# A change to a kernel

A Trainium2 kernel in raw Bass. Each change is traced through the code before it is run; then its result is given, and at the end why.

## The inputs

From the reference program:

~~~python
kernel_name = 'mk_vit_tower_cls_d2_tok_img768_r4_a4e19a'
~~~

The reference program's inputs, by name, type and shape:

~~~text
x: float32 [16, 3, 128, 128]
cls_tok: float32 [1, 1, 192]
L0_tok_ln1_g: float32 [768]
L0_tok_ln1_b: float32 [768]
L0_tok_W: float32 [768, 192]
L0_tok_b: float32 [192]
L0_tok_ln2_g: float32 [192]
L0_tok_ln2_b: float32 [192]
L0_attn_Wq: float32 [192, 192]
L0_attn_Wk: float32 [192, 192]
L0_attn_Wv: float32 [192, 192]
L0_attn_Wo: float32 [192, 192]
L0_ffn_attn_q: float32 [4, 192, 768]
L0_ffn_attn_k: float32 [4, 192, 768]
L0_ffn_attn_v: float32 [4, 192, 768]
L0_ffn_attn_o: float32 [4, 768, 192]
L0_ffn_ffn_wi: float32 [4, 192, 768]
L0_ffn_ffn_wo: float32 [4, 768, 192]
L0_ffn_ln1: float32 [4, 192]
L0_ffn_ln2: float32 [4, 192]
L0_ffn_ln_f: float32 [192]
L0_ffn_rel_emb: float32 [32, 12]
L0_ffn_gate_w: float32 [2, 192, 8]
L0_ffn_moe_w1: float32 [2, 8, 192, 768]
L0_ffn_moe_w2: float32 [2, 8, 768, 192]
L1_attn_sc_token: float32 [1, 196, 192]
L1_attn_W_qkv: float32 [192, 576]
L1_attn_W_proj: float32 [192, 192]
L1_attn_b_proj: float32 [192]
L1_ffn_w_fc_sh: float32 [192, 192]
L1_ffn_w_proj_sh: float32 [192, 192]
L1_ffn_w1: float32 [8, 192, 192]
L1_ffn_w2: float32 [8, 192, 192]
L1_ffn_router_w: float32 [8, 192]
L1_ffn_balance_bias: float32 [8]
~~~

## The kernel

This version passes the check below. Parts that the changes do not touch are left out, as marked.

~~~python
import numpy as np
import concourse.bass as bass
from concourse import mybir
from contextlib import ExitStack
F32 = mybir.dt.float32
U32 = mybir.dt.uint32
ALU = mybir.AluOpType
ACT = mybir.ActivationFunctionType
AX = mybir.AxisListType
ds = bass.ds
IMAGES, SIDE, PATCH, COLORS = 16, 8, 16, 3
D, DP = 192, 96
N = SIDE * SIDE + 1
GI = 4
G = IMAGES // GI
T = GI * N
HEADS, DH, DK = 12, 16, 64
F = 768
FC = F // 128
E = 8
SC = 196
SCH = SC // 2
HB = 6
NBUCKETS, MAX_DISTANCE = 32, 128
def bucket_one_hot():
    rel = np.arange(N - 1, -N, -1)
    nb, exact = NBUCKETS // 2, NBUCKETS // 4
    n = np.abs(rel)
    scale = np.float32(np.log(MAX_DISTANCE / exact))
    large = exact + (np.log(np.maximum(n, 1).astype(np.float32) / np.float32(exact)) / scale
                     * np.float32(nb - exact)).astype(np.int32)
    bucket = (rel > 0) * nb + np.where(n < exact, n, np.minimum(large, nb - 1))
    return (np.arange(NBUCKETS)[:, None] == bucket[None, :]).astype(np.float32)
class Count:
    LEAD = 4
    def __init__(self, sem, per):
        self.sem, self.per = sem, per
    def at(self, step, n):
        return (step + self.LEAD) * self.per + n
def vit_tower(nc, a, out):
    ctx = ExitStack()
    with ctx:
        def sb(name, shape, dt=F32):
            return ctx.enter_context(nc.sbuf_tensor(name, shape, dt))
        def ps(name, shape):
            return ctx.enter_context(nc.psum_tensor(name, shape, F32))
        counts = {}
        def count(name, engine, per=1):
            c = Count(ctx.enter_context(nc.semaphore(name)), per)
            counts.setdefault(engine, []).append(c)
            return c
        def sem(name):
            return ctx.enter_context(nc.semaphore(name))
        hT = sb("hT", [DP, 2, IMAGES * N])
        uT = sb("uT", [DP, 2, IMAGES * N])
# ... lines 56 to 73 left out
        P = sb("P", [128, GI, HEADS * N])
        PT = sb("PT", [128, 2, HEADS * N])
# ... lines 76 to 85 left out
        slots = sb("slots", [128, 4])
# ... lines 87 to 101 left out
        def part(p, *shape):
            n = int(np.prod(shape))
            x = moe[0:p, at[0]:at[0] + n]
            at[0] += n
            assert at[0] <= E * (2 * F + FC * D)
            names = "abcd"[:len(shape)]
            return x.rearrange(f"p ({' '.join(names)}) -> p {' '.join(names)}",
                               **dict(zip(names, shape))) if len(shape) > 1 else x
        X = part(128, COLORS * PATCH, SIDE * PATCH)
# ... lines 111 to 129 left out
        tv = part(DP, 2, D)
# ... lines 131 to 135 left out
        lv = part(DP, 2, D)
# ... lines 137 to 141 left out
        PL = part(N, 2, HEADS, N + SC)
# ... lines 143 to 146 left out
        q3 = qT[:, 0:3, :]
        lsq = hid[0:DP, :, :, :].rearrange("p a j t -> p (a j) t")[:, 0:2 * G, :].rearrange("p (g c) t -> p g c t", c=2)
        lrn = hid[0:DP, 1, 2:2 + G, :]
        kz = hid[:, :, :, :].rearrange("p a (b j) t -> p (a b) j t", b=2)
        va = v[:, :, 0:4 * 64].rearrange("p i (a x) -> p i a x", a=4)
# ... lines 152 to 157 left out
        xg = xn1
        pq = ps("pq", [128, 4, 512])
        pa = [pq[:, 0, :], pq[:, 1, :]]
        pb = [pq[:, 2, :], pq[:, 3, :]]
        py = ps("py", [128, 2, 512])
        pnc = ps("pnc", [128, 2, 512])
        pn, pc = pnc[:, 0, :], pnc[:, 1, :]
        spread = [pn, pc]
        pv_small = pnc[0:N, :, :].rearrange("p b x -> p (b x)")
        ctx_at = 256
        JOBS = [("q", j) for j in range(FC)] + [("k", j) for j in range(FC)]
# ... lines 169 to 175 left out
        def place(h, starts):
            return h % starts * (HEADS // starts) + h // starts
        def by_dve(job):
            return job[0] in "so" or (job[0] == "pt" and job[2] == 1)
        NJ = len(JOBS)
        NJD = sum(by_dve(j) for j in JOBS)
# ... lines 182 to 184 left out
        def bank(k):
            return pq[:, (k - A2) % 4, :] if k >= A2 else pa[k % 2]
# ... lines 187 to 199 left out
        l_sd = count("l_sd", "scalar")
        l_inv = count("l_inv", "vector")
        l_done = count("l_done", "vector")
# ... lines 203 to 217 left out
        t_bev = sem("t_bev")
        a_xg = count("a_xg", "vector")
        a_qk = count("a_qk", "tensor", 6)
        a_qkv = count("a_qkv", "scalar", 6 + GI)
        a_v = count("a_v", "tensor", GI)
        a_s = count("a_s", "tensor", GI)
        a_sqr = count("a_sqr", "scalar", GI)
# ... lines 225 to 231 left out
        a_res = count("a_res", "vector")
# ... lines 233 to 270 left out
        b_xg = count("b_xg", "vector")
        b_qk = count("b_qk", "tensor", 6)
        b_v = count("b_v", "tensor", GI)
        b_qkv = count("b_qkv", "scalar", 6 + GI)
        b_s = count("b_s", "tensor", HB * GI)
        b_mx = count("b_mx", "vector", HB * GI)
        b_ex = count("b_ex", "scalar", HB * GI)
# ... lines 278 to 285 left out
        b_res = count("b_res", "vector", 2)
# ... lines 287 to 300 left out
        def credits(eng, name):
            for c in counts.get(name, []):
                eng.sem_inc(c.sem, c.LEAD * c.per)
        def wait(eng, c, step, n):
            eng.wait_ge(c.sem, c.at(step, n))
        def grp(x, g):
            return x[:, :, ds(g * T, T)]
        def over(x, n):
            return x.unsqueeze(1).broadcast_to([x.shape[0], n, x.shape[1]])
        def norms_before1(t):
            return n_ms.at(0, 0) + (t * 2 - 1 if not (isinstance(t, int) and t == 0) else 0)
        def norms_before2(t):
            return n_ms.at(0, 0) + t * 2 + 2
        block = ctx.enter_context(nc.Block())
        def columns(eng, column):
            column(0, 0)
            column(1, 1)
            with eng.Fori(1, SIDE // 2 - 1) as it:
                for par in range(2):
                    column(it * 2 + par, par)
            column(SIDE - 2, 0)
            column(SIDE - 1, 1)
# ... lines 323 to 339 left out
        def _(sp):
# ... lines 341 to 365 left out
            def row(name, i):
                return a[name][ds(i, 1), :, :].rearrange("l (c p) n -> p (l c) n", c=2)
            def row128(name, i):
                return a[name][ds(i, 1), :, :].rearrange("l (j p) n -> p (l j) n", p=128)
# ... lines 370 to 389 left out
            for k, w in enumerate((lq, lk)):
                for c in range(2):
                    sp.dma_start(w[:, c, :].rearrange("p (h d) -> p h d", h=HEADS)[:, :, 0:DH],
                                 a["L1_attn_W_qkv"][c * DP:(c + 1) * DP, k * D:(k + 1) * D]
                                 .rearrange("p (h d) -> p h d", h=HEADS)).then_inc(s_lw, 16)
            sp.dma_start(lv, a["L1_attn_W_qkv"][:, 2 * D:3 * D].rearrange("(c p) n -> p c n", c=2)).then_inc(s_lw, 16)
            sp.dma_start(lp, a["L1_attn_W_proj"].rearrange("(c p) n -> p c n", c=2)).then_inc(s_lw, 16)
            sp.dma_start(scT, a["L1_attn_scT"].rearrange("(c p) n -> p c n", c=2)).then_inc(s_lw, 16)
# ... lines 398 to 409 left out
        TW = 16 * 14
        CONSTS = 21
        LW = 16 * (4 + 4 + 2 + 2 * E + 1)
        @block.gpsimd
        def _(pool):
# ... lines 415 to 417 left out
            pool.memset(onec[:, :], 1.0).then_inc(s_const, 1)
            pool.memset(slots[:, :], 0.0).then_inc(s_const, 1)
            pool.memset(P[:, :, :], 0.0).then_inc(s_const, 1)
            pool.memset(PT[:, :, :], 0.0).then_inc(s_const, 1)
# ... lines 422 to 431 left out
            for s in range(4):
                pool.memset(slots[32 * s:32 * s + 32, s:s + 1], 1.0).then_inc(s_const, 1)
            pool.wait_ge(s_const, 18)
            pool.affine_select(out=ident[:, :], in_=ident[:, :], compare_op=ALU.not_equal, fill=1.0,
# ... lines 436 to 440 left out
            def ln_block(k):
                for g in range(G):
                    wait(pool, l_xc, k * G + g, 1)
                    pool.tensor_tensor(lsq[:, g, 0, :], grp(uT, g)[:, 0, :], grp(uT, g)[:, 0, :], ALU.mult).then_inc(l_sq0.sem, 1)
            ln_block(0)
            ln_block(1)
            def n1(t):
                wait(pool, y_used, t - G, 1)
                pool.wait_ge(n_ms.sem, norms_before1(t))
                u = grp(uT, t % G)
                pool.tensor_tensor(sq1[:, :, :], u, u, ALU.mult).then_inc(n_sq.sem, 1)
            def a2(t, g):
                pass
            def a1n2(layer, t, tb, gb, kind):
                if tb is not None:
                    wait(pool, j_dve, tb, NJD)
                    pool.wait_ge(n_ms.sem, norms_before2(tb))
                    pool.tensor_tensor(sqg[:, :, :], grp(uT, gb), grp(uT, gb), ALU.mult).then_inc(n_sq.sem, 1)
                if t is not None:
                    n1(t + 1)
                    def norm(i):
                        wait(pool, p_inv, t, i + 1)
                        pi = P[0:N, i, :].rearrange("p (h k) -> p h k", h=HEADS)
                        pool.tensor_tensor(pi, pi, sm[:, i, :].unsqueeze(2).broadcast_to([N, HEADS, N]),
                                           ALU.mult).then_inc(p_nrm.sem, 1)
                    for i in range(GI):
                        norm(i)
            def b(kind, pair, layer, t, m, g, ta):
                pass
            def first_n1(t):
                if isinstance(t, int):
                    n1(t)
            wait(pool, l_done, 2 * G - 1, 1)
            t5_layers(pool, first_n1, a2, a1n2, b)
            with pool.Fori(0, G) as g:
                wait(pool, y_used, 4 * G - 1, 1)
                wait(pool, f_ms, g - 1, 1)
                pool.tensor_tensor(sqg[:, :, :], grp(uT, g), grp(uT, g), ALU.mult).then_inc(f_sq.sem, 1)
            wait(pool, y_done, 4 * G - 1, 1)
            for w in (lq, lk):
# ... lines 481 to 494 left out
        def _(act):
# ... lines 496 to 500 left out
            def gains(w, par):
                for half in range(2):
                    wait(act, t_tr, w, half + 1)
                    if half == 0:
                        wait(act, t_y, w - 2, 1)
                    for c in range(COLORS):
                        act.activation(xt[:, par, half * 3 + c, :], pa[half][:, c * 128:(c + 1) * 128],
                                       ACT.Identity, scale=gb1[:, 0, half, c:c + 1],
                                       bias=gb1[:, 1, half, c:c + 1]).then_inc(t_ev.sem, 1)
            def column(w, par):
                if not (isinstance(w, int) and w == SIDE - 1):
                    gains(w + 1, 1 - par)
                wait(act, t_ych, w, 3)
                act.activation(rs2[:, par:par + 1], mv2[:, par, 1:2], ACT.Sqrt, bias=eps5[:, :]).then_inc(t_ysd.sem, 1)
            gains(0, 0)
            columns(act, column)
            def ln_block(k):
                for g in range(G):
                    wait(act, l_xc, k * G + g, 1)
                    act.activation(lsq[:, g, 1, :], grp(uT, g)[:, 1, :], ACT.Square).then_inc(l_sq1.sem, 1)
                for g in range(G):
                    wait(act, l_var, k * G + g, 1)
                    act.activation(lrn[:, g, :], pq[0:DP, g, 0:T], ACT.Sqrt, bias=eps5[0:DP, :]).then_inc(l_sd.sem, 1)
            ln_block(0)
            with act.Fori(0, G) as g:
                for j in range(6):
                    wait(act, a_qk, g, j + 1)
                    if j == 0:
                        wait(act, a_s, g - 1, GI)
                    if j < 3:
                        last = act.activation(q3[:, j, :], pa[j % 2][:, 0:T], ACT.Copy)
                    else:
                        for s in range(4):
                            last = act.activation(kz[:, s, j - 3, :], pa[j % 2][:, 0:T], ACT.Copy, scale=slots[:, s:s + 1])
                    last.then_inc(a_qkv.sem, 1)
                for i in range(GI):
                    wait(act, a_v, g, i + 1)
                    act.activation(va[0:N, i, :, 0:3 * DH], pb[i % 2][0:N, 0:D].rearrange("p (a x) -> p a x", a=4),
                                   ACT.Copy).then_inc(a_qkv.sem, 1)
                def square(i):
                    wait(act, a_s, g, i + 1)
                    act.activation(P[0:N, i, :].rearrange("p (b x) -> p b x", b=4), pq[0:N, :, 0:3 * N], ACT.Square,
                                   scale=0.25, bias=onec[0:N, :]).then_inc(a_sqr.sem, 1)
                square(0)
                square(1)
                for i in range(GI):
                    if i + 2 < GI:
                        square(i + 2)
                    wait(act, a_yt, g, i + 1)
                    act.activation(cT[:, :, i * N:(i + 1) * N], pc[0:DP, ctx_at:ctx_at + 2 * N].rearrange("p (c n) -> p c n", c=2),
                                   ACT.Copy).then_inc(a_ct.sem, 1)
            ln_block(1)
            def n1(t):
                act.wait_ge(n_ms.sem, norms_before1(t) + 1)
                act.activation(rn[:, :], pn[0:DP, 0:T], ACT.Sqrt, bias=eps6[0:DP, :]).then_inc(n_sd.sem, 1)
            def empty(t, job, dst, src, **kw):
                wait(act, j_full, t, job_at[job] + 1)
                act.activation(dst, src, ACT.Copy).then_inc(j_act.sem, 1)
            def a2(t, g):
                for k in range(A2, NJ):
                    job = JOBS[k]
                    if by_dve(job):
                        continue
                    i = job[1]
                    if job[0] == "pt":
                        empty(t, job, PT[0:N, i % 2, 0:HB * N], bank(k)[0:N, 0:HB * N])
                    else:
                        empty(t, job, ctxT[:, :, i * N:(i + 1) * N],
                              bank(k)[:, 0:HB * N].rearrange("p (j n) -> p j n", j=FC))
            def relus(t, ks, kind, m):
                for k in ks:
                    if k == 0:
                        wait(act, y_done, t - 1, 1)
                    wait(act, u_full[kind], m, k + 1)
                    act.activation(hid[:, 0, k, :], pb[k % 2][:, 0:T], ACT.Relu).then_inc(h_act[kind].sem, 1)
            def a1n2(layer, t, tb, gb, kind):
                def projections(k0):
                    for k in range(k0, k0 + FC):
                        empty(t, JOBS[k], (qT if k < FC else kT)[:, k % FC, :], pa[k % 2][:, 0:T])
# ... lines 580 to 595 left out
            def b(kind, pair, layer, t, m, g, ta):
# ... lines 597 to 602 left out
                if kind == 1:
                    wait(act, g_ch, m, 7)
                    act.activation(gw[:, :, 1:2], gw[:, :, 0:1], ACT.Exp).then_inc(g_exp.sem, 1)
                    for e in range(1, E + 1):
                        if e >= 2:
                            wait(act, d_done, m, e - 1)
                        for k in range(FC):
                            wait(act, u_full[1], m, e * FC + k + 1)
                            act.activation(hid[:, e % 2, k, :], pb[k % 2][:, 0:T], ACT.Gelu).then_inc(h_act[1].sem, 1)
            def exp(t, i):
                wait(act, p_sub, t, i + 1)
                act.activation(P[0:N, i, :], P[0:N, i, :], ACT.Exp).then_inc(p_exp.sem, 1)
# ... lines 615 to 617 left out
                wait(act, f_res, g - 1, 1)
                act.activation(rn[:, :], pn[0:DP, 0:T], ACT.Sqrt, bias=eps6[0:DP, :]).then_inc(f_sd.sem, 1)
            ln_block(2)
            for j in range(3):
                act.wait_ge(b_sc, j + 1)
                for s in range(4):
                    last = act.activation(ksc[:, s, j, :], pa[j % 2][:, 0:SC], ACT.Copy, scale=slots[:, s:s + 1])
                last.then_inc(b_scv, 1)
            for j in range(2):
                act.wait_ge(b_sc, 4 + j)
                act.activation(vsc[:, j, :], pb[j % 2][0:SCH, 0:D], ACT.Copy).then_inc(b_scv, 1)
            with act.Fori(0, G) as g:
                for j in range(6):
                    wait(act, b_qk, g, j + 1)
                    if j < 3:
                        last = act.activation(q3[:, j, :], pa[j % 2][:, 0:T], ACT.Copy, scale=DH ** -0.5)
                    else:
                        for s in range(4):
                            last = act.activation(kz[:, s, j - 3, :], pa[j % 2][:, 0:T], ACT.Copy, scale=slots[:, s:s + 1])
                    last.then_inc(b_qkv.sem, 1)
                for i in range(GI):
                    wait(act, b_v, g, i + 1)
                    act.activation(v[0:N, i, 0:D], pb[i % 2][0:N, 0:D], ACT.Copy).then_inc(b_qkv.sem, 1)
                def exps(i, s):
                    wait(act, b_mx, g, HB * i + s + 1)
                    if s == 0:
                        wait(act, b_pt, g, HB * max(0, i - 1))
                    for h in (2 * s, 2 * s + 1):
                        last = act.activation(PL[:, i % 2, h, :], pq[0:N, h % 4, 0:N + SC], ACT.Exp, bias=mx[:, i, h:h + 1],
                                              accum_out=sm[:, i, h:h + 1])
                    last.then_inc(b_ex.sem, 1)
                def empty_ct(i):
                    wait(act, b_yt, g, i + 1)
                    act.activation(cT[:, :, i * N:(i + 1) * N], pc[0:DP, ctx_at:ctx_at + 2 * N].rearrange("p (c n) -> p c n", c=2),
                                   ACT.Copy).then_inc(b_ct.sem, 1)
                for s in range(HB):
                    exps(0, s)
                for i in range(GI + 1):
                    for s in range(HB):
                        if i + 1 < GI:
                            exps(i + 1, s)
                        if s == 3 and i >= 2:
                            empty_ct(i - 2)
                empty_ct(GI - 1)
            ln_block(3)
            with act.Fori(0, G) as g:
                wait(act, r_log, g, 1)
                act.activation(lg[:, :, :].rearrange("p i e -> p (i e)"), pn[0:N, 0:GI * E], ACT.Sigmoid).then_inc(r_sig.sem, 1)
                for e in range(E + 1):
                    wait(act, r_sqr, g, e - 2) if e >= 3 else wait(act, r_sqr, g - 1, E + 1)
                    for k in range(2):
                        wait(act, r_up, g, 2 * e + k + 1)
                        act.activation(mlp[:, e % 3, k, :], pb[k][0:DP, 0:T], ACT.Relu).then_inc(r_act.sem, 1)
        @block.vector
        def _(dve):
            credits(dve, "vector")
            nlink = [0]
            def link(ins, c, step, fixed=False):
                nlink[0] += 1
                ins.then_inc(c.sem, 1)
                wait(dve, c, step, nlink[0])
                if fixed:
                    dve.sem_inc(s_held, 1)
# ... lines 681 to 692 left out
            def normalised(w, par):
                wait(dve, t_tr, w - 2, 2)
                dve.tensor_scalar(xnt[:, par, :].rearrange("p (r q) -> p r q", q=PATCH),
                                  X[:, :, ds(w * PATCH, PATCH)],
                                  mv1[:, ds(w, 1), 0:1].rearrange("p a b -> p (a b)"), rs1[:, ds(w, 1)],
                                  ALU.subtract, ALU.mult).then_inc(t_xn.sem, 1)
            def to_stream(w):
                wait(dve, t_yt, w, 1)
                for c in range(2):
                    last = dve.tensor_scalar(
                        hT[:, c, :].rearrange("p (b n) -> p b n", n=N)[:, :, 1:N]
                        .rearrange("p b (h w) -> p b h w", w=SIDE)[:, :, :, ds(w, 1)]
                        .rearrange("p b h w -> p b (h w)"),
                        pn[0:DP, c * 128:(c + 1) * 128].rearrange("p (b h) -> p b h", b=IMAGES),
                        gb2[:, 0, c:c + 1], gb2[:, 1, c:c + 1], ALU.mult, ALU.add)
                last.then_inc(t_h.sem, 1)
# ... lines 709 to 730 left out
            for s in range(2):
                dve.wait_ge(t_bias, s + 1)
                k0, k1 = s * 33, min(N, (s + 1) * 33)
                for b in range(2):
                    dve.tensor_copy(biasq[:, b * HB * N:(b + 1) * HB * N].rearrange("p (h k) -> p h k", h=HB)[:, :, k0:k1],
                                    pb[s][0:N, 0:(k1 - k0) * HEADS].rearrange("p (k h b) -> p b h k", b=2, h=HB)[:, b]
                                    ).then_inc(t_bev, 1)
            def ln_block(k):
                for g in range(G):
                    wait(dve, l_mean, k * G + g, 1)
                    dve.tensor_tensor(grp(uT, g), grp(hT, g), over(pq[0:DP, g, 0:T], 2), ALU.subtract).then_inc(l_xc.sem, 1)
                for g in range(G):
                    s = k * G + g
                    wait(dve, l_sd, s, 1)
                    dve.reciprocal(lrn[:, g, :], lrn[:, g, :]).then_inc(l_inv.sem, 1)
                    wait(dve, l_inv, s, 1)
                    dve.tensor_tensor(grp(uT, g), grp(uT, g), over(lrn[:, g, :], 2), ALU.mult).then_inc(l_done.sem, 1)
            def own_heads(i, y, n):
                for a0 in range(0, HEADS, n):
                    last = dve.tensor_tensor(
                        yc[:, i % 2, a0 * DH:(a0 + n) * DH].rearrange("p (h d) -> p h d", h=n),
                        y[:, a0 * 64:a0 * 64 + n * (64 + DH)].rearrange("p (h x) -> p h x", x=64 + DH)[:, :, 0:DH],
                        sm[:, i, a0:a0 + n].unsqueeze(2).broadcast_to([N, n, DH]), ALU.mult)
                return last
# ... lines 755 to 757 left out
            with dve.Fori(0, G) as g:
                wait(dve, a_v, g - 1, GI)
                wait(dve, l_done, G - 1, 1)
                dve.tensor_copy(xg[:, :, :], grp(uT, g)).then_inc(a_xg.sem, 1)
                def twice(i):
                    wait(dve, a_sqr, g, i + 1)
                    p = P[0:N, i, :].rearrange("p (h n) -> p h n", h=HEADS)
                    dve.scalar_tensor_tensor(p, p, 1.0, over(tmask, HEADS), ALU.add, ALU.mult).then_inc(a_a.sem, 1)
# ... lines 766 to 778 left out
                wait(dve, a_o, g, 1)
                dve.tensor_tensor(grp(hT, g), grp(hT, g), py[0:DP, :, 0:T], ALU.add).then_inc(a_res.sem, 1)
            wait(dve, a_res, G - 1, 1)
            ln_block(1)
            def norm(dst, which, g, layer, nth, signal):
                dve.wait_ge(n_sd.sem, nth)
                dve.reciprocal(rn[:, :], rn[:, :]).then_inc(n_inv.sem, 1)
                dve.wait_ge(n_inv.sem, nth)
                for c in range(2):
                    last = dve.scalar_tensor_tensor(dst[:, c, :], uT[:, c, ds(g * T, T)],
                                                    lnw[:, ds(layer, 1), which, c],
                                                    rn[:, :], ALU.mult, ALU.mult)
                last.then_inc(signal.sem, 1)
            def n1(t):
                wait(dve, j_full, t - 1, job_at[("v", GI - 1, 1)] + 1)
                norm(xn1, 0, t % G, t // G, norms_before1(t) + 1, n_x1)
            def a2(t, g):
                for i in range(GI):
                    k = job_at[("pt", i, 1)]
                    wait(dve, j_full, t, k + 1)
                    dve.tensor_copy(PT[0:N, i % 2, HB * N:], bank(k)[0:N, 0:HB * N]).then_inc(j_dve.sem, 1)
                n1(t + 1)
                for c in range(2):
                    k = job_at[("o", c)]
                    wait(dve, j_full, t, k + 1)
                    u = uT[:, c, ds(g * T, T)]
                    dve.tensor_tensor(u, u, bank(k)[0:DP, 0:T], ALU.add).then_inc(j_dve.sem, 1)
# ... lines 806 to 811 left out
                    def total(i):
                        wait(dve, p_exp, t, i + 1)
                        dve.reduce_sum(sm[:, i, :], P[0:N, i, :].rearrange("p (h k) -> p h k", h=HEADS), AX.X).then_inc(p_sum.sem, 1)
                        wait(dve, p_sum, t, i + 1)
                        dve.reciprocal(sm[:, i, :], sm[:, i, :]).then_inc(p_inv.sem, 1)
# ... lines 817 to 832 left out
            def first_n1(t):
                if isinstance(t, int):
                    n1(t)
# ... lines 836 to 861 left out
            def top2(link, src):
                for i in range(GI):
                    last = dve.max(top[:, i, :], src[:, i, :])
                link(last, fixed=True)
                for i in range(GI):
                    last = dve.max_index(idx[:, i, :], top[:, i, :], src[:, i, :])
                link(last)
                link(dve.tensor_copy(idf[:, :, :], idx[:, :, :]))
                link(dve.tensor_tensor(m1[:, :, :], iot[:, :, :], idf[:, :, 0:1].broadcast_to([N, GI, E]), ALU.is_equal))
                link(dve.tensor_tensor(m2[:, :, :], iot[:, :, :], idf[:, :, 1:2].broadcast_to([N, GI, E]), ALU.is_equal))
# ... lines 872 to 874 left out
            with dve.Fori(0, G) as g:
# ... lines 876 to 879 left out
                for c in range(2):
                    ins = dve.scalar_tensor_tensor(xg[:, c, :], uT[:, c, ds(g * T, T)], lnf[:, c:c + 1],
                                                   rn[:, :], ALU.mult, ALU.mult)
                    link(ins, f_ch, g)
                dve.tensor_tensor(grp(hT, g), grp(hT, g), xg[:, :, :], ALU.add).then_inc(f_res.sem, 1)
            wait(dve, f_res, G - 1, 1)
            ln_block(2)
            with dve.Fori(0, G) as g:
                wait(dve, b_v, g - 1, GI)
                wait(dve, l_done, 3 * G - 1, 1)
                dve.tensor_copy(xg[:, :, :], grp(uT, g)).then_inc(b_xg.sem, 1)
                def maxima(i, s):
                    wait(dve, b_s, g, HB * i + s + 1)
                    b = 2 * (s % 2)
                    dve.tensor_reduce(mx[:, i, 2 * s:2 * s + 2], pq[0:N, b:b + 2, 0:N + SC], AX.X, ALU.max,
                                      negate=True).then_inc(b_mx.sem, 1)
                for s in range(HB):
                    maxima(0, s)
                def own(i):
                    wait(dve, b_ex, g, HB * (i + 1))
                    dve.reciprocal(sm[:, i, :], sm[:, i, :]).then_inc(b_ri.sem, 1)
                    wait(dve, b_ri, g, i + 1)
                    wait(dve, b_y, g, i + 1)
                    wait(dve, b_yt, g, max(0, i - 1))
                    own_heads(i, pv_small, 4).then_inc(b_yn.sem, 1)
# ... lines 905 to 921 left out
                for c in range(2):
                    h = hT[:, c, ds(g * T, T)]
                    dve.scalar_tensor_tensor(h, py[0:DP, c, 0:T], bpr[:, c:c + 1], h, ALU.add, ALU.add).then_inc(b_res.sem, 1)
            wait(dve, b_res, G - 1, 2)
            ln_block(3)
            with dve.Fori(0, G) as g:
                nlink[0] = 0
                wait(dve, r_dn, g - 1, E + 1)
                wait(dve, l_done, 4 * G - 1, 1)
                dve.tensor_copy(xg[:, :, :], grp(uT, g)).then_inc(r_xg.sem, 1)
                wait(dve, r_sig, g, 1)
                ch = lambda x, **kw: link(x, r_ch, g, **kw)
# ... lines 934 to 944 left out
                for e in range(1, E + 1):
# ... lines 946 to 948 left out
                    if e >= 3:
                        wait(dve, r_dn, g, e - 2)
                    dve.tensor_tensor(h2, hb, over(spread[e % 2][0:DP, 0:T], 2), ALU.mult).then_inc(r_mul.sem, 1)
                wait(dve, r_dn, g, E + 1)
                dve.tensor_tensor(grp(hT, g), grp(hT, g), py[0:DP, :, 0:T], ALU.add).then_inc(r_res.sem, 1)
        @block.tensor
        def _(pe):
            credits(pe, "tensor")
            def mm2(dst, lhs, rhs):
                for c in range(2):
                    last = pe.matmul(dst, lhs(c), rhs(c), start=c == 0, stop=c == 1)
                return last
            pe.wait_ge(s_const, CONSTS)
            pe.wait_ge(s_tw, TW)
            def pixels(w, par):
                wait(pe, t_xn, w, 1)
                for half in range(2):
                    wait(pe, t_ev, w - 1, 3 * half + 3)
                    for c in range(COLORS):
                        k = c * 256 + half * 128
                        last = pe.transpose(pa[half][:, c * 128:(c + 1) * 128], xnt[:, par, k:k + 128], ident[:, :])
                    last.then_inc(t_tr.sem, 1)
            def features(w, par):
                wait(pe, t_yn, w, 1)
                wait(pe, t_h, w - 1, 1)
                for c in range(2):
                    last = pe.transpose(pn[0:DP, c * 128:(c + 1) * 128], ynt[:, par, c * DP:(c + 1) * DP], ident[:, :])
                last.then_inc(t_yt.sem, 1)
            def column(w, par):
                if not (isinstance(w, int) and w == SIDE - 1):
                    pixels(w + 1, 1 - par)
                if not (isinstance(w, int) and w == 0):
                    features(w - 1, 1 - par)
                wait(pe, t_ev, w, 6)
                wait(pe, t_ych, w - 1, 1)
                for j in range(6):
                    last = pe.matmul(pb[0][:, 0:D], xt[:, par, j, :], wtok[:, j // 3, j % 3, :], start=j == 0, stop=j == 5)
                last.then_inc(t_y.sem, 1)
# ... lines 987 to 992 left out
                last = pe.matmul(pb[s][0:N, kk * HEADS:(kk + 1) * HEADS], onehot[:, N - 1 - k:2 * N - 1 - k], rel,
                                 start=True, stop=True)
                if k in (32, N - 1):
                    last.then_inc(t_bias, 1)
            def ln_block(k):
                for g in range(G):
                    mm2(pq[0:DP, g, 0:T], lambda c: ones[:, :], lambda c: grp(hT, g)[:, c, :]).then_inc(l_mean.sem, 1)
                for g in range(G):
                    wait(pe, l_sq0, k * G + g, 1)
                    wait(pe, l_sq1, k * G + g, 1)
                    mm2(pq[0:DP, g, 0:T], lambda c: ones[:, :], lambda c: lsq[:, g, c, :]).then_inc(l_var.sem, 1)
            pe.wait_ge(t_cls, 1)
            pe.wait_ge(t_bev, 4)
            ln_block(0)
            pe.wait_ge(s_aw, 16 * 6)
            pe.wait_ge(t_bev, 4)
            with pe.Fori(0, G) as g:
                wait(pe, a_xg, g, 1)
                for j in range(6):
                    if j < 2:
                        wait(pe, a_sqr, g - 1, GI)
                    else:
                        wait(pe, a_qkv, g, j - 1)
                    w = tq if j < 3 else tk
                    mm2(pa[j % 2][:, 0:T], lambda c: w[:, c, (j % 3) * 128:(j % 3 + 1) * 128],
                        lambda c: xg[:, c, :]).then_inc(a_qk.sem, 1)
                for i in range(GI):
                    if i >= 2:
                        wait(pe, a_qkv, g, 6 + i - 1)
                    mm2(pb[i % 2][0:N, 0:D], lambda c: xg[:, c, i * N:(i + 1) * N], lambda c: tv[:, c, :]).then_inc(a_v.sem, 1)
                wait(pe, a_qkv, g, 6 + GI)
                def scores_of(i):
                    wait(pe, a_sqr, g, i)
                    for h in range(HEADS):
                        last = pe.matmul(pq[0:N, h % 4, h // 4 * N:(h // 4 + 1) * N],
                                         kz[:, h % 4, h // 4, i * N:(i + 1) * N],
                                         q3[:, h // 4, i * N:(i + 1) * N], start=True, stop=True)
                    last.then_inc(a_s.sem, 1)
                def values(i):
                    wait(pe, a_a, g, i + 1)
                    wait(pe, a_yn, g, i)
                    for h in range(HEADS):
                        if h == 512 // 64:
                            wait(pe, a_ct, g, i)
                        last = pe.matmul(pv_small[:, h * 64:(h + 1) * 64], P[:, i, place(h, 4) * N:(place(h, 4) + 1) * N],
                                         va[:, i, h // 3, :], start=True, stop=True)
                    last.then_inc(a_y.sem, 1)
                scores_of(0)
                scores_of(1)
                values(0)
                for i in range(GI):
                    if i + 2 < GI:
                        scores_of(i + 2)
                    wait(pe, a_yn, g, i + 1)
                    wait(pe, a_ct, g, i)
                    for c in range(2):
                        last = pe.transpose(pc[0:DP, ctx_at + c * N:ctx_at + (c + 1) * N], yc[:, i % 2, c * DP:(c + 1) * DP], ident[0:N, 0:N])
                    last.then_inc(a_yt.sem, 1)
                    if i + 1 < GI:
                        values(i + 1)
                wait(pe, a_ct, g, GI)
                wait(pe, a_res, g - 1, 1)
                for o in range(2):
                    last = mm2(py[0:DP, o, 0:T], lambda c: to[:, c, o * DP:(o + 1) * DP], lambda c: cT[:, c, :])
                last.then_inc(a_o.sem, 1)
            wait(pe, a_res, G - 1, 1)
            ln_block(1)
            def n1(t):
                pe.wait_ge(n_sq.sem, norms_before1(t) + 1)
                pe.wait_ge(n_sd.sem, norms_before1(t))
                mm2(pn[0:DP, 0:T], lambda c: ones[:, :], lambda c: sq1[:, c, :]).then_inc(n_ms.sem, 1)
            def bank_free(t, k):
                if A2 + 2 <= k < A2 + 4:
                    return
                step, kk = (t - 1, NJ + k - 2) if k < 2 else (t, k - 4 if k >= A2 + 4 else k - 2)
                mine = by_dve(JOBS[kk])
                n = sum(by_dve(j) == mine for j in JOBS[:kk + 1])
                wait(pe, j_dve if mine else j_act, step, n)
            def a2(t, g):
                for k in range(A2, NJ):
# ... lines 1073 to 1095 left out
            def a1n2(layer, t, tb, gb, kind):
                def projections(w, k0):
                    for j in range(FC):
                        bank_free(t, k0 + j)
                        mm2(pa[(k0 + j) % 2][:, 0:T], lambda c: w[:, c, j * 128:(j + 1) * 128], lambda c: xn1[:, c, :]).then_inc(j_full.sem, 1)
                if t is not None:
                    pe.wait_ge(w_a, (layer + 1) * 4 * 16)
                    wait(pe, n_x1, t, 1)
                    projections(wq, 0)
                if tb is not None:
                    pe.wait_ge(n_sq.sem, norms_before2(tb) + 1)
                    pe.wait_ge(n_sd.sem, norms_before2(tb))
                    mm2(pn[0:DP, 0:T], lambda c: ones[:, :], lambda c: sqg[:, c, :]).then_inc(n_ms.sem, 1)
                if t is not None:
                    projections(wk, FC)
                    for i in range(GI):
                        for s in range(2):
                            k = job_at[("v", i, s)]
                            bank_free(t, k)
                            mm2(pa[k % 2][0:N, 0:F // 2], lambda c: xn1[:, c, i * N:(i + 1) * N],
                                lambda c: wv[:, c, s * F // 2:(s + 1) * F // 2]).then_inc(j_full.sem, 1)
                        scores(t, i)
            def scores(t, i):
                wait(pe, j_act, t, 2 * FC)
                for s in range(2):
                    k = job_at[("s", i, s)]
                    bank_free(t, k)
                    for hh in range(HB):
                        h = 2 * hh + s
                        r = DK * s
                        last = pe.matmul(pa[k % 2][0:N, hh * N:(hh + 1) * N],
                                         qT[r:r + DK, h // 2, i * N:(i + 1) * N],
                                         kT[r:r + DK, h // 2, i * N:(i + 1) * N], start=True, stop=True)
                    last.then_inc(j_full.sem, 1)
            def b(kind, pair, layer, t, m, g, ta):
                def up(e):
                    for k in range(FC):
                        w = wi[:, :, :] if e == 0 else w1[:, e - 1]
                        if e == 0 and k == 0:
                            wait(pe, n_x2, t, 1)
                            pe.wait_ge(w_b, (layer + 1) * 2 * 16)
                        if e or k >= 2:
                            wait(pe, h_act[kind], m, e * FC + k - 1)
                        mm2(pb[k % 2][:, 0:T], lambda c: w[:, c, k * 128:(k + 1) * 128],
                            lambda c: xn2[:, c, :]).then_inc(u_full[kind].sem, 1)
                def down(e, experts):
                    w = wf[:, :, :] if e == 0 else w2[:, e - 1]
                    for o in range(2):
                        for k in range(FC):
                            last = pe.matmul(py[0:DP, o, 0:T], w[:, k, o * DP:(o + 1) * DP], hid[:, e % 2, k, :],
                                             start=e == 0 and k == 0, stop=e == experts and k == FC - 1)
                    return last
# ... lines 1148 to 1168 left out
                def weights(e):
                    pe.matmul(spread[e % 2][:, 0:T], sel[:, e - 1, :], cwT[:, :], start=True, stop=True).then_inc(c_full.sem, 1)
                weights(1)
                for e in range(1, E + 1):
                    if e < E:
                        up(e + 1)
                        weights(e + 1)
                    wait(pe, h_mul, m, 2 * e)
                    last = down(e, E)
                    last.then_inc((d_done if e < E else y_done).sem, 1)
            wait(pe, l_sd, 2 * G - 1, 1)
            t5_layers(pe, n1, a2, a1n2, b)
            with pe.Fori(0, G) as g:
                wait(pe, f_sq, g, 1)
                wait(pe, f_sd, g - 1, 1)
                mm2(pn[0:DP, 0:T], lambda c: ones[:, :], lambda c: sqg[:, c, :]).then_inc(f_ms.sem, 1)
            wait(pe, f_res, G - 1, 1)
            wait(pe, f_sd, G - 1, 1)
            ln_block(2)
            pe.wait_ge(s_lw, LW)
            wait(pe, l_sd, 3 * G - 1, 1)
            for j in range(3):
                if j == 2:
                    pe.wait_ge(b_scv, 1)
                mm2(pa[j % 2][:, 0:SC], lambda c: lk[:, c, j * 128:(j + 1) * 128], lambda c: scT[:, c, :]).then_inc(b_sc, 1)
            for j in range(2):
                mm2(pb[j][0:SCH, 0:D], lambda c: scT[:, c, j * SCH:(j + 1) * SCH], lambda c: lv[:, c, :]).then_inc(b_sc, 1)
            pe.wait_ge(b_scv, 5)
            with pe.Fori(0, G) as g:
                wait(pe, b_xg, g, 1)
                for j in range(6):
                    if j < 2:
                        wait(pe, b_ex, g - 1, HB * GI)
                    else:
                        wait(pe, b_qkv, g, j - 1)
                    w = lq if j < 3 else lk
                    mm2(pa[j % 2][:, 0:T], lambda c: w[:, c, (j % 3) * 128:(j % 3 + 1) * 128],
                        lambda c: xg[:, c, :]).then_inc(b_qk.sem, 1)
                for i in range(GI):
                    if i >= 2:
                        wait(pe, b_qkv, g, 6 + i - 1)
                    mm2(pb[i % 2][0:N, 0:D], lambda c: xg[:, c, i * N:(i + 1) * N], lambda c: lv[:, c, :]).then_inc(b_v.sem, 1)
                wait(pe, b_qkv, g, 6 + GI)
                def two_scores(i, s):
                    if HB * i + s >= 2:
                        wait(pe, b_ex, g, HB * i + s - 1)
                    for h in (2 * s, 2 * s + 1):
                        q = q3[:, h // 4, i * N:(i + 1) * N]
                        pe.matmul(pq[0:N, h % 4, 0:N], q, kz[:, h % 4, h // 4, i * N:(i + 1) * N], start=True, stop=True)
                        last = pe.matmul(pq[0:N, h % 4, N:N + SC], q, ksc[:, h % 4, h // 4, :], start=True, stop=True)
                    last.then_inc(b_s.sem, 1)
                def transpose_ctx(i):
                    wait(pe, b_yn, g, i + 1)
                    wait(pe, b_ct, g, i)
                    for c in range(2):
                        last = pe.transpose(pc[0:DP, ctx_at + c * N:ctx_at + (c + 1) * N], yc[:, i % 2, c * DP:(c + 1) * DP], ident[0:N, 0:N])
                    last.then_inc(b_yt.sem, 1)
                for s in range(HB):
                    two_scores(0, s)
                def transposes(i, s):
                    if s >= 2 or i:
                        wait(pe, b_pe, g, HB * i + s - 1)
                    else:
                        wait(pe, b_res, g - 1, 2)
                    if s < 4:
                        wait(pe, b_ex, g, HB * i + (3 * s + 4) // 2)
                        for k in range(HB):
                            h, j = 3 * s + k // 2, k % 2
                            last = pe.transpose(py[0:SCH, s % 2, k * N:(k + 1) * N],
                                                PL[:, i % 2, h, N + j * SCH:N + (j + 1) * SCH], ident[0:N, 0:N])
                    else:
                        for k in range(HB):
                            last = pe.transpose(py[0:N, s % 2, k * N:(k + 1) * N], PL[:, i % 2, HB * (s - 4) + k, 0:N], ident[0:N, 0:N])
                    last.then_inc(b_pt.sem, 1)
                def two_values(i, s):
# ... lines 1244 to 1270 left out
                last.then_inc(b_o.sem, 1)
            wait(pe, b_res, G - 1, 2)
            ln_block(3)
            wait(pe, l_sd, 4 * G - 1, 1)
            with pe.Fori(0, G) as g:
                wait(pe, r_xg, g, 1)
# ... lines 1277 to 1280 left out
                def up(e):
                    for k in range(2):
                        if e:
                            wait(pe, r_act, g, 2 * e + k - 1)
                        mm2(pb[k][0:DP, 0:T], lambda c: fup[:, e, c, k * DP:(k + 1) * DP],
                            lambda c: xg[:, c, :]).then_inc(r_up.sem, 1)
                def down(e):
                    for o in range(2):
                        for c in range(2):
                            last = pe.matmul(py[0:DP, o, 0:T], fdn[:, e, c, o * DP:(o + 1) * DP], mlp[:, e % 3, 2 + c, :],
                                             start=e == 0 and c == 0, stop=e == E and c == 1)
                    last.then_inc(r_dn.sem, 1)
                def weights(e):
                    pe.matmul(spread[e % 2][:, 0:T], sel[:, e - 1, :], cwT[:, :], start=True, stop=True).then_inc(r_c.sem, 1)
                up(0)
                up(1)
# ... lines 1297 to 1314 left out
_AS_THEY_ARE = [
# ... lines 1316 to 1320 left out
def kernel(**inputs):
# ... lines 1322 to 1340 left out
    a = {n[3:]: nc.dram_tensor(n, x.shape, _mybir.dt.from_np(x.dtype), kind="ExternalInput").ap()
         for n, x in arrays.items()}
    out = nc.dram_tensor("out_T", (D, IMAGES * N), F32, kind="ExternalOutput").ap()
# ... lines 1344 to 1347 left out
~~~

## The check

Each version is built for the chip and then run in the instruction-level simulator with its race detector on. The run must end, and the outputs must be finite and agree with the reference within bounds. A version can fail by a data race, a semaphore race, a deadlock, NaN or inf, wrong values, a read of memory that it has not written, or a refusal by the build. The simulator fills memory that was never written with NaN and refuses most reads of bytes that still belong to an earlier tile.

## Change 1, to the kernel above

~~~diff
--- before.py
+++ after.py
@@ -525,23 +525,21 @@
             with act.Fori(0, G) as g:
                 for j in range(6):
                     wait(act, a_qk, g, j + 1)
-                    if j == 0:
-                        wait(act, a_s, g - 1, GI)
                     if j < 3:
-                        last = act.activation(q3[:, j, :], pa[j % 2][:, 0:T], ACT.Copy)
+                        last = act.activation(q3[:, j, :], spread[j % 2][:, 0:T], ACT.Copy)
                     else:
                         for s in range(4):
-                            last = act.activation(kz[:, s, j - 3, :], pa[j % 2][:, 0:T], ACT.Copy, scale=slots[:, s:s + 1])
+                            last = act.activation(kz[:, s, j - 3, :], spread[j % 2][:, 0:T], ACT.Copy, scale=slots[:, s:s + 1])
                     last.then_inc(a_qkv.sem, 1)
-                for i in range(GI):
-                    wait(act, a_v, g, i + 1)
-                    act.activation(va[0:N, i, :, 0:3 * DH], pb[i % 2][0:N, 0:D].rearrange("p (a x) -> p a x", a=4),
-                                   ACT.Copy).then_inc(a_qkv.sem, 1)
                 def square(i):
                     wait(act, a_s, g, i + 1)
                     act.activation(P[0:N, i, :].rearrange("p (b x) -> p b x", b=4), pq[0:N, :, 0:3 * N], ACT.Square,
                                    scale=0.25, bias=onec[0:N, :]).then_inc(a_sqr.sem, 1)
                 square(0)
+                for i in range(GI):
+                    wait(act, a_v, g, i + 1)
+                    act.activation(va[0:N, i, :, 0:3 * DH], py[0:N, i % 2, 0:D].rearrange("p (a x) -> p a x", a=4),
+                                   ACT.Copy).then_inc(a_qkv.sem, 1)
                 square(1)
                 for i in range(GI):
                     if i + 2 < GI:
@@ -630,14 +628,11 @@
                 for j in range(6):
                     wait(act, b_qk, g, j + 1)
                     if j < 3:
-                        last = act.activation(q3[:, j, :], pa[j % 2][:, 0:T], ACT.Copy, scale=DH ** -0.5)
+                        last = act.activation(q3[:, j, :], spread[j % 2][:, 0:T], ACT.Copy, scale=DH ** -0.5)
                     else:
                         for s in range(4):
-                            last = act.activation(kz[:, s, j - 3, :], pa[j % 2][:, 0:T], ACT.Copy, scale=slots[:, s:s + 1])
+                            last = act.activation(kz[:, s, j - 3, :], spread[j % 2][:, 0:T], ACT.Copy, scale=slots[:, s:s + 1])
                     last.then_inc(b_qkv.sem, 1)
-                for i in range(GI):
-                    wait(act, b_v, g, i + 1)
-                    act.activation(v[0:N, i, 0:D], pb[i % 2][0:N, 0:D], ACT.Copy).then_inc(b_qkv.sem, 1)
                 def exps(i, s):
                     wait(act, b_mx, g, HB * i + s + 1)
                     if s == 0:
@@ -652,6 +647,9 @@
                                    ACT.Copy).then_inc(b_ct.sem, 1)
                 for s in range(HB):
                     exps(0, s)
+                    if s < GI:
+                        wait(act, b_v, g, s + 1)
+                        act.activation(v[0:N, s, 0:D], py[0:N, s % 2, 0:D], ACT.Copy).then_inc(b_qkv.sem, 1)
                 for i in range(GI + 1):
                     for s in range(HB):
                         if i + 1 < GI:
@@ -1007,20 +1005,12 @@
             pe.wait_ge(s_aw, 16 * 6)
             pe.wait_ge(t_bev, 4)
             with pe.Fori(0, G) as g:
-                wait(pe, a_xg, g, 1)
                 for j in range(6):
-                    if j < 2:
-                        wait(pe, a_sqr, g - 1, GI)
-                    else:
+                    if j >= 2:
                         wait(pe, a_qkv, g, j - 1)
                     w = tq if j < 3 else tk
-                    mm2(pa[j % 2][:, 0:T], lambda c: w[:, c, (j % 3) * 128:(j % 3 + 1) * 128],
-                        lambda c: xg[:, c, :]).then_inc(a_qk.sem, 1)
-                for i in range(GI):
-                    if i >= 2:
-                        wait(pe, a_qkv, g, 6 + i - 1)
-                    mm2(pb[i % 2][0:N, 0:D], lambda c: xg[:, c, i * N:(i + 1) * N], lambda c: tv[:, c, :]).then_inc(a_v.sem, 1)
-                wait(pe, a_qkv, g, 6 + GI)
+                    mm2(spread[j % 2][:, 0:T], lambda c: w[:, c, (j % 3) * 128:(j % 3 + 1) * 128],
+                        lambda c: uT[:, c, ds(g * T, T)]).then_inc(a_qk.sem, 1)
                 def scores_of(i):
                     wait(pe, a_sqr, g, i)
                     for h in range(HEADS):
@@ -1037,8 +1027,17 @@
                         last = pe.matmul(pv_small[:, h * 64:(h + 1) * 64], P[:, i, place(h, 4) * N:(place(h, 4) + 1) * N],
                                          va[:, i, h // 3, :], start=True, stop=True)
                     last.then_inc(a_y.sem, 1)
+                wait(pe, a_qkv, g, 6)
                 scores_of(0)
+                wait(pe, a_xg, g, 1)
+                for i in range(GI):
+                    if i < 2:
+                        wait(pe, a_res, g - 1, 1)
+                    else:
+                        wait(pe, a_qkv, g, 6 + i - 1)
+                    mm2(py[0:N, i % 2, 0:D], lambda c: xg[:, c, i * N:(i + 1) * N], lambda c: tv[:, c, :]).then_inc(a_v.sem, 1)
                 scores_of(1)
+                wait(pe, a_qkv, g, 6 + GI)
                 values(0)
                 for i in range(GI):
                     if i + 2 < GI:
@@ -1195,20 +1194,12 @@
                 mm2(pb[j][0:SCH, 0:D], lambda c: scT[:, c, j * SCH:(j + 1) * SCH], lambda c: lv[:, c, :]).then_inc(b_sc, 1)
             pe.wait_ge(b_scv, 5)
             with pe.Fori(0, G) as g:
-                wait(pe, b_xg, g, 1)
                 for j in range(6):
-                    if j < 2:
-                        wait(pe, b_ex, g - 1, HB * GI)
-                    else:
+                    if j >= 2:
                         wait(pe, b_qkv, g, j - 1)
                     w = lq if j < 3 else lk
-                    mm2(pa[j % 2][:, 0:T], lambda c: w[:, c, (j % 3) * 128:(j % 3 + 1) * 128],
-                        lambda c: xg[:, c, :]).then_inc(b_qk.sem, 1)
-                for i in range(GI):
-                    if i >= 2:
-                        wait(pe, b_qkv, g, 6 + i - 1)
-                    mm2(pb[i % 2][0:N, 0:D], lambda c: xg[:, c, i * N:(i + 1) * N], lambda c: lv[:, c, :]).then_inc(b_v.sem, 1)
-                wait(pe, b_qkv, g, 6 + GI)
+                    mm2(spread[j % 2][:, 0:T], lambda c: w[:, c, (j % 3) * 128:(j % 3 + 1) * 128],
+                        lambda c: uT[:, c, ds(g * T, T)]).then_inc(b_qk.sem, 1)
                 def two_scores(i, s):
                     if HB * i + s >= 2:
                         wait(pe, b_ex, g, HB * i + s - 1)
@@ -1224,7 +1215,17 @@
                         last = pe.transpose(pc[0:DP, ctx_at + c * N:ctx_at + (c + 1) * N], yc[:, i % 2, c * DP:(c + 1) * DP], ident[0:N, 0:N])
                     last.then_inc(b_yt.sem, 1)
                 for s in range(HB):
+                    wait(pe, b_qkv, g, 4 + s // 2)
                     two_scores(0, s)
+                    if s < GI:
+                        if s == 0:
+                            wait(pe, b_xg, g, 1)
+                        if s < 2:
+                            wait(pe, b_res, g - 1, 2)
+                        else:
+                            wait(pe, b_qkv, g, 6 + s - 1)
+                        mm2(py[0:N, s % 2, 0:D], lambda c: xg[:, c, s * N:(s + 1) * N], lambda c: lv[:, c, :]).then_inc(b_v.sem, 1)
+                wait(pe, b_qkv, g, 6 + GI)
                 def transposes(i, s):
                     if s >= 2 or i:
                         wait(pe, b_pe, g, HB * i + s - 1)
~~~

### Trace

1. The hunks, in the diff's order.
 - ACT, loop a: the wait on `a_s, g - 1, GI` goes. The q/k copies read `spread[j % 2]` (banks `pn`, `pc`) instead of `pa`. The `va` copies read `py` and move after `square(0)`.
 - ACT, loop b: the q/k copies read `spread`. The `v` copies move into the `exps(0, s)` loop and read `py`.
 - PE, loop a: the waits on `a_xg` and on `a_sqr, g - 1, GI` go from the top. The q/k matmuls write `spread` and read `uT[:, c, ds(g * T, T)]`. The four v matmuls move after `scores_of(0)`, write `py`, and carry waits on `a_xg`, `a_res` and `a_qkv`.
 - PE, loop b: the same, with `b_xg`, `b_ex`, `b_res`, `b_qkv`. The v matmuls are interleaved with `two_scores(0, s)`.

2. ACT, loop a, the removed `a_s` wait. It kept `q3` and `kz` from being overwritten while the previous group's scores read them. In trip g, `square(3)` runs `wait(act, a_s, g, 4)`, and ACT reaches trip g+1 only after that. All four score groups have completed by then, so the removed wait adds nothing.

3. `va` and the ordering of `a_qkv`. Trip g: six q/k increments give 6, and `square(0)` touches a different semaphore. `va` 0 to 3 then give 7 to 10. PE waits for 7 before v matmul i=2 and for 8 before i=3, where `py` halves 0 and 1 have just been read. `values(0)` follows `wait(pe, a_qkv, g, 6 + GI)`. The old readers of `va` finished before `a_yt` of image 3, which ACT waited for. These counts fit.

4. Does loop a deadlock? PE needs `a_qkv` 6 before `scores_of(0)`, and ACT supplies it from the first six matmuls. ACT waits for `a_s` 1 in `square(0)`, then PE issues v 0 and v 1, ACT copies v 0, PE issues v 2, and so on. `scores_of(1)` waits for `a_sqr` 1, already given. DVE's `xg` copy waits for `a_v, g - 1, GI`, which was met in the previous trip. There is no cycle.

5. Loop a, PSUM reuse between trips. `spread[0]` and `spread[1]` lie in the banks of `pv_small` and of the context transposes. The last reads are `own_heads` for image 3 and the ACT copy to `cT`. PE passes `wait(pe, a_yn, g, i + 1)` with i=3 and `wait(pe, a_ct, g, GI)` before the output projection. The next trip's j=0 and j=1 are therefore ordered after both. `py` is written by v 0 and v 1 of g+1 after `wait(pe, a_res, g - 1, 1)`, which covers the DVE read of trip g. Within a trip, the output projection follows the `a_qkv` 10 wait. For `pq`, `scores_of(0)` waits for `a_sqr.at(g, 0)`, equal to all GI squares of trip g-1.

6. Loop a, the source of the q/k matmuls. Who writes `uT`, and what makes PE wait for it? `ln_block(0)` on DVE first writes the centred value:
 `dve.tensor_tensor(grp(uT, g), grp(hT, g), over(...), ALU.subtract).then_inc(l_xc.sem, 1)`
 and later the normalised one, in place:
 `dve.tensor_tensor(grp(uT, g), grp(uT, g), over(lrn[:, g, :], 2), ALU.mult).then_inc(l_done.sem, 1)`.
 The second write comes after `l_sd` and `l_inv`, and is announced by `l_done`.

7. PE's waits before the new read, in order. In `ln_block(0)` PE waits for `l_mean`'s operands and then, for each g, `l_sq0` and `l_sq1`. Those show that the squares of the centred `uT` exist. It then issues the variance matmuls into `pq`. After them come `pe.wait_ge(s_aw, 16 * 6)` and `pe.wait_ge(t_bev, 4)`: weight DMAs and the bias evacuations. Then trip g=0, j=0: no wait at all, as the `a_xg` wait was removed and `a_qkv` is asked for only with `j >= 2`. The matmul reads `uT[:, 0, 0:260]`.

8. Could another wait imply `l_done`? DVE's chain for group 0 is: PE's variance matmul completes, ACT takes the square root (`l_sd`), DVE takes the reciprocal (`l_inv`), DVE multiplies into `uT`. PE waits on none of these after its own `l_var`. The DMA code behind `s_aw` is partly left out, so an indirect tie to `l_done` there is not visible; its printed role is the six weight loads. `t_bev` is incremented by bias copies issued on DVE before `ln_block(0)`, so it cannot carry the order either. Before the change the order came from `a_xg`, whose DVE instruction follows `wait(dve, l_done, G - 1, 1)`. The wait now stands after `scores_of(0)`, behind all six q/k matmuls.

9. The effect in trip 0. PE's queue runs from the last variance matmul directly into the q projection of group 0, while ACT's Sqrt and DVE's reciprocal and multiply are still to come. PE reads 260 columns of `uT` that DVE writes with nothing ordering the two. Engines run independently and synchronise only through semaphores, as the Trainium skill states in its architecture overview. The q values may also come from centred rather than normalised data, but the unordered pair exists whatever the timing. For j=2, `a_qkv` 1 requires only ACT's copy of j=0; ACT's program order places that after all of its Sqrts, still not after DVE's multiply.

10. Later trips of loop a: PE waited for `a_xg` in trip 0, which follows `l_done` for all four groups, so trips 1 to 3 are ordered. The fault is in trip 0.

11. Loop b, the same read. PE waits for `l_sd, 3 * G - 1` and `b_scv` 5. Both come from ACT: `l_sd` is the Sqrt, and `b_scv` the copies after it. DVE's last steps of `ln_block(2)` need `l_sd` but follow it. Again no `l_done` is awaited before j=0 of trip 0. The scene-context projections take time, but supply no order.

12. Remaining parts of loop b. `two_scores(0, s)` uses `kz[..., h // 4]`, with h // 4 = s // 2 for heads 2s and 2s+1, and `4 + s // 2` gives 4, 4, 5, 5, 6, 6: the matching k blocks. The dropped `b_ex, g - 1, HB * GI` is covered by the transposes of image 3, s=3: 18 + (9+4)//2 = 24. `v` copies use `b_qkv` 7 to 10, with PE asking for 7 at s=2 and 8 at s=3, after `exps(0, 0)` and `exps(0, 1)`. No cycle appears. `two_values` is partly left out; the finding does not rest on it.

13. Operand legality: `py[0:N, i % 2, 0:D]` holds 192 fp32 columns of one bank, and `spread` 260; both are below 512. ACT may read PSUM.

14. Weighing. The bank moves and semaphore counts close. The early read of `uT` does not: in loop a, trip 0, the DVE multiply and the PE matmul have no printed order, on every schedule. It is met first, ahead of loop b's copy of it and ahead of any comparison of wrong values. The forecast is a data race on `uT`; wrong values are the runner-up should the detector miss the pair.

Verdict before the run: it fails with a data race (chance of passing: 4 in 100).

### Result

The version failed with a data race.

~~~text
RaceCondition: Single-core race (core 0)
WRITE(uT) without proper synchronization with prior op READ(uT) which is PE instruction #197, but this WRITE is only synchronized with PE instructions through #187.
Prior Instruction I-4830 :  PE Matmult out=[dt.float32@pnc_set+512:[[1024, 128], [1, 260]]] in=[dt.float32@uT_set:R[PE_tmp_4826][[2080, 96], [1, 260]], dt.float32@moe_set+12137:[[21504, 96], [1, 128]]] start_tensor_calc=False stop_tensor_calc=True tile_size=(128, 128) tile_position=(0, 0)  update:S[a_qk]++1
Current Instruction I-2797 : DVE TensorTensor wait:S[l_inv]>=5 out=[dt.float32@uT_set:[[2080, 96], [1040, 2], [1, 260]]] in=[dt.float32@uT_set:[[2080, 96], [1040, 2], [1, 260]], dt.float32@hid_set+2080:[[3120, 96], [0, 2], [1, 260]]] op=AluOpType.mult  update:S[l_done]++1
~~~

## Trying a fix

Steps 7 to 9. The DVE write waiting for `l_inv` >= 5, or (0 + 4) * 1 + 1, is group 0's multiply in `ln_block(0)`; PE instruction #197 is an odd-j, c=1 q/k read. PE must wait for `l_done` before both loops, since step 11's loop b repeats it.

~~~diff
--- before.py
+++ after.py
@@ -1005,4 +1005,5 @@
             pe.wait_ge(s_aw, 16 * 6)
             pe.wait_ge(t_bev, 4)
+            wait(pe, l_done, G - 1, 1)
             with pe.Fori(0, G) as g:
                 for j in range(6):
@@ -1194,4 +1195,5 @@
                 mm2(pb[j][0:SCH, 0:D], lambda c: scT[:, c, j * SCH:(j + 1) * SCH], lambda c: lv[:, c, :]).then_inc(b_sc, 1)
             pe.wait_ge(b_scv, 5)
+            wait(pe, l_done, 3 * G - 1, 1)
             with pe.Fori(0, G) as g:
                 for j in range(6):
~~~

The waits ask for `l_done` 8 and 16: four credits plus four multiplies for each of one and three finished norms. DVE reaches both without the loops' matmuls, so no deadlock arises. Later `l_done` increments follow `a_res` or `b_res`, hence PE's waits. They also order the `lrn` reads in `hid` before ACT's `kz` writes. The remaining risk is a PSUM reuse in loop b, whose output projection is partly left out. Chance of passing: 88 in 100.

The patched version passed the check.

The run confirms the two waits together, in the simulator, not on a chip; neither hunk was run alone. The patch cures the fault and keeps the change's bank moves and its reads of `uT`. The waits ask for all four groups, as the DVE waits before `a_xg` and `b_xg` do, though trip 0's q/k matmuls read group 0 only. "without the loops' matmuls" holds only for the loop behind each wait: value 16 also needs loop a, through `a_res`. "before both loops" is one possible place; a wait inside, before j=0, would also do.

## Why change 1 failed

The rule decides the case: engines are ordered only by semaphores, and unsynced access to the same memory is a real hazard, as the Trainium skill's architecture overview states. Before the change the q/k matmuls read `xg` after `a_xg` or `b_xg`, whose copies follow a DVE wait on `l_done`. A chip is exposed too: q could be computed from centred, unnormalised data.

The trace in hindsight. The forecast was right, and by the real cause. Steps 6 to 9 decided it.

Step 7 is false in "PE waits for `l_mean`'s operands": `ln_block` on PE has no wait before the mean matmuls. The waits printed just before the block are `t_cls` 1 and `t_bev` 4. The finding does not depend on it.

Step 8 left open an indirect tie through the left-out DMA code behind `s_aw`; the message settles that there is none for this pair. Step 11's second fault, in loop b, was never reached by the failing run. The patched version removes it with `wait(pe, l_done, 3 * G - 1, 1)`, and its pass agrees with the closures of the bank and count steps in the simulator only.

To carry over. When an instruction is changed to read the source of a copy instead of the copy, list what the copy's semaphore also implied, here `l_done`. Then check that the read is still ordered after the last write of that source, in every trip, the first included.
